# A change to a kernel

A Trainium2 kernel in raw Bass. Each change is traced through the code before it is run; then its result is given, and at the end why.

## The inputs

From the reference program:

~~~python
kernel_name = 'mk_conv_seq_d4_conv_nchw384_r2_b30434'
~~~

The reference program's inputs, by name, type and shape:

~~~text
x: float32 [2, 192, 112, 112]
L0_conv_qkv_w: float32 [192, 576]
L0_conv_proj_w: float32 [192, 192]
L0_conv_proj_b: float32 [192]
L0_conv_ln1_g: float32 [192]
L0_conv_ln1_b: float32 [192]
L0_conv_ln2_g: float32 [192]
L0_conv_ln2_b: float32 [192]
L0_conv_fc1_w: float32 [192, 768]
L0_conv_fc1_b: float32 [768]
L0_conv_fc2_w: float32 [768, 192]
L0_conv_fc2_b: float32 [192]
L1_conv_fusion_w: float32 [192, 384]
L1_conv_fusion_b: float32 [192]
L1_conv_ln_w: float32 [192]
L1_conv_ln_b: float32 [192]
L2_conv_dw_w: float32 [192, 1, 7, 7]
L2_conv_dw_b: float32 [192]
L2_conv_ln_w: float32 [192]
L2_conv_ln_b: float32 [192]
L2_conv_w1: float32 [192, 768]
L2_conv_b1: float32 [768]
L2_conv_grn_gamma: float32 [768]
L2_conv_grn_beta: float32 [768]
L2_conv_w2: float32 [768, 192]
L2_conv_b2: float32 [192]
L3_conv_w_lk: float32 [192, 1, 13, 13]
L3_conv_w_b0: float32 [192, 1, 5, 5]
L3_conv_w_b1: float32 [192, 1, 7, 7]
L3_conv_w_b2: float32 [192, 1, 7, 7]
L3_conv_w_b3: float32 [192, 1, 3, 3]
L3_conv_w_b4: float32 [192, 1, 3, 3]
L3_conv_w_b5: float32 [192, 1, 3, 3]
L3_conv_bn_gamma: float32 [7, 192]
L3_conv_bn_beta: float32 [7, 192]
L3_conv_bn_mean: float32 [7, 192]
L3_conv_bn_var: float32 [7, 192]
~~~

## The kernel

This version passes the check below. Parts that the changes do not touch are left out, as marked.

~~~python
import concourse.bass as bass
from concourse import mybir
from contextlib import ExitStack
F32 = mybir.dt.float32
ALU = mybir.AluOpType
ACT = mybir.ActivationFunctionType
AX = mybir.AxisListType
C = 192
KC = 2
CH = C // KC
HID = 4 * C
MC = HID // 128
IMG, BY, BX = 2, 14, 7
HW = 112
PER = BY * BX
NB = IMG * PER
NS = IMG * BY
NH, HD = 8, 24
ROW = HW * 8
KW = 13
GP = 40
GROWS = 32
GSZ = GROWS * GP
GRUN = 24 * GP
# ... lines 25 to 27 left out
WRAPC = 6
class Step:
    def __init__(self, g, j, unroll):
        self.g, self.j, self.unroll = g, j, unroll
    def back(self, lag):
        return Step(self.g, self.j - lag, self.unroll)
# ... lines 34 to 39 stand in the diff
    def reached(self, k):
        return not self.fixed or self.n >= k
    def inside(self, count):
        return not self.fixed or 0 <= self.n < count
    def buf(self, ring):
        return self.j % ring
    def turn(self, ring):
        return self.g * (self.unroll // ring) + self.j // ring
# ... lines 48 to 56 left out
def at_hand(eng, value):
    return value if isinstance(value, int) else eng.snap(eng.to_reg(value))
def view(ap, dims, shift=0):
    return bass.AP(ap.tensor, ap.offset + shift, [list(ap.ap[0])] + [list(d) for d in dims])
def at(ap, i):
    return ap[:, bass.ds(i, 1)].rearrange("p o c -> p (o c)")
class Scope:
    def __init__(self, nc, tag, stack):
        self.nc, self.tag, self.stack = nc, tag, stack
    def sb(self, name, shape):
        return self.stack.enter_context(self.nc.sbuf_tensor(f"{self.tag}_{name}", shape, F32))
# ... lines 68 to 71 left out
def prepare(nc, a, d, stack):
# ... lines 73 to 76 left out
    wt = [s.sb(f"taps{i}", [CH, KC, k, k]) for i, k in enumerate(side)]
    w7 = s.sb("taps7", [CH, KC, 7, 7])
    bn = s.sb("bn", [CH, 4, KC, 7])
    merged = s.sb("merged", [CH, KC, KW, KW])
    inv = s.sb("inv", [CH, KC, 7])
    half = s.sb("half", [CH, KC, 7])
    shift = s.sb("shift", [CH, KC, 7])
    bias = s.sb("bias", [CH, KC])
    zrow = s.sb("zrow", [CH, KC, HW])
    padded = [[s.sb(f"pad{i}{h}", [CH, KC, GSZ]) for h in range(2)] for i in range(2)]
    loaded, var_ok, inv_ok, zeroed, built, biased, stored, chain, cleared = (
        s.sem(x) for x in ("loaded", "var_ok", "inv_ok", "zeroed", "built", "biased", "stored", "chain", "cleared"))
    nload = len(taps) + 1 + 4
    with nc.Block() as block:
        @block.sync
        def _(sp):
            for t, name in zip(wt, taps):
                sp.dma_start(t[:, :, :, :], a["L3_conv_" + name].rearrange("(k p) o y x -> p k (o y) x", k=KC)).then_inc(loaded, 16)
            sp.dma_start(w7[:, :, :, :], a["L2_conv_dw_w"].rearrange("(k p) o y x -> p k (o y) x", k=KC)).then_inc(loaded, 16)
            for i, name in enumerate(("gamma", "beta", "mean", "var")):
                sp.dma_start(bn[:, i, :, :], a["L3_conv_bn_" + name].rearrange("(k p) j -> p k j", k=KC)).then_inc(loaded, 16)
# ... lines 98 to 109 left out
        def _(pool):
# ... lines 111 to 115 left out
            pool.wait_ge(loaded, 16 * nload)
            nc.gpsimd.tensor_scalar(bn[:, 3], bn[:, 3], 1e-5, None, ALU.add).then_inc(var_ok, 1)
# ... lines 118 to 121 left out
        def _(dve):
# ... lines 123 to 127 left out
            dve.wait_ge(loaded, 16 * nload)
            dve.wait_ge(inv_ok, 1)
            dve.wait_ge(cleared, 5)
            then(nc.vector.tensor_tensor(inv[:, :, :], inv[:, :, :], bn[:, 0], ALU.mult))
            then(nc.vector.tensor_tensor(shift[:, :, :], inv[:, :, :], bn[:, 2], ALU.mult))
            then(nc.vector.tensor_tensor(shift[:, :, :], bn[:, 1], shift[:, :, :], ALU.subtract))
            nc.vector.reduce_sum(bias[:, :], shift[:, :, :], AX.X).then_inc(biased, 1)
            for k in range(KC):
                then(nc.vector.tensor_scalar(merged[:, k], wt[0][:, k], inv[:, k, 0:1], None, ALU.mult))
                for j in range(1, 7):
                    lo, st = KW // 2 - side[j] // 2 * dilation[j], dilation[j]
                    sub = merged[:, k, lo:KW - lo:st, lo:KW - lo:st]
                    then(nc.vector.scalar_tensor_tensor(sub, wt[j][:, k], inv[:, k, j:j + 1], sub, ALU.mult, ALU.add))
            for i, (src, side_i) in enumerate(((w7, 7), (merged, KW))):
                off = (KW - side_i) // 2
                for h in range(2):
                    for k in range(KC):
                        rows = padded[i][h][:, k, :].rearrange("p (r g) -> p r g", g=GP)[:, GR0 + off:GR0 + off + side_i]
                        then(nc.vector.tensor_copy(rows[:, :, GC0[h] + off:GC0[h] + off + side_i], src[:, k]))
                        if h:
                            n = WRAPC - off
                            then(nc.vector.tensor_copy(rows[:, :, GWRAP + off:GWRAP + off + n], src[:, k, :, 0:n]))
            nc.vector.nop().then_inc(built, 1)
def attention(nc, a, d, X, PS, stack):
    s = Scope(nc, "att", stack)
    XR, XB = 4, 12
    wqk = s.sb("wqk", [CH, KC, 4, 4, 32])
    wv = s.sb("wv", [CH, KC, C])
    wp = s.sb("wp", [CH, KC, C])
    gb = s.sb("gb", [CH, 2, KC])
    pb = s.sb("pb", [128, C])
    ident = s.sb("ident", [128, 128])
    x = s.sb("x", [128, XR, C])
    st = s.sb("st", [128, 2, 6])
    mv = s.sb("mv", [128, 4, 2])
    ve = s.sb("ve", [128, 2])
    rs = s.sb("rs", [128, 4])
    mhalf = s.sb("mhalf", [128, 1])
    xn = s.sb("xn", [128, 2, C])
# ... lines 167 to 176 stand in the diff
    ot = s.sb("ot", [CH, 2, KC, 128])
# ... lines 178 to 195 stand in the diff
            nc.sync.dma_start(wv[:, :, :], a["L0_conv_qkv_w"].rearrange("(k p) n -> p k n", k=KC)[:, :, 2 * C:3 * C]).then_inc(wloaded, 16)
            nc.sync.dma_start(wp[:, :, :], a["L0_conv_proj_w"].rearrange("(k p) n -> p k n", k=KC)).then_inc(wloaded, 16)
            nc.sync.dma_start(gb[:, 0, :], a["L0_conv_ln1_g"].rearrange("(k p) -> p k", k=KC)).then_inc(wloaded, 16)
            nc.sync.dma_start(gb[:, 1, :], a["L0_conv_ln1_b"].rearrange("(k p) -> p k", k=KC)).then_inc(wloaded, 16)
            nc.sync.dma_start(pb[:, :], a["L0_conv_proj_b"].partition_broadcast(128)).then_inc(wloaded, 16)
            sp.wait_ge(ready, 1)
            for k in range(KC):
                for ch in range(4):
                    src = a["L0_conv_qkv_w"][k * CH:(k + 1) * CH, ch * CH:(ch + 1) * CH].rearrange("p (h e) -> p h e", e=HD)
                    nc.sync.dma_start(wqk[:, k, ch, :, 0:HD], src).then_inc(wloaded, 16)
            def body(t):
                if t.reached(XR):
                    sp.wait_ge(q["xn_ready"], t.n - XR + 1)
                    sp.wait_ge(q["xpb_ready"], t.n - XR + 1)
                sp.dma_start(x[:, t.buf(XR), :], d["x"][bass.ds(t.n, 1)].rearrange("o p c -> (o p) c")).then_inc(loaded[t.buf(XR)], 16)
            run_steps(sp, NB, U, HEAD, 0, body)
        @block.gpsimd
        def _(pool):
            nc.gpsimd.memset(wqk[:, :, :, :, :], 0.0).then_inc(ready, 1)
            nc.gpsimd.memset(mhalf[:, :], -0.5).then_inc(ready, 1)
            nc.gpsimd.memset(ident[:, :], 0.0).then_inc(ready, 1)
            nc.gpsimd.memset(vbd[:, :, :, :, :, :], 0.0).then_inc(ready, 1)
            pool.wait_ge(ready, 4)
            nc.gpsimd.affine_select(out=ident[:, :], in_=ident[:, :], compare_op=ALU.not_equal, fill=1.0, base=0,
                                    pattern=[[-1, 128]], channel_multiplier=1).then_inc(ready, 1)
            pool.wait_ge(wloaded, 16 * 13)
            def body(t):
                if t.inside(NB):
                    reached = at_hand(pool, t.n + 1)
                    pool.wait_ge(ready, READY)
                    pool.wait_ge(q["aggr"], reached)
                    nc.gpsimd.tensor_scalar(ve[:, t.buf(2):t.buf(2) + 1], mv[:, t.buf(4), 1:2], 1e-5, None, ALU.add).then_inc(q["var_ok"], 1)
                    pool.wait_ge(q["var_ok"], t.n + 1)
                    if t.reached(4):
                        pool.wait_ge(q["xn_ready"], t.n - 3)
                    nc.gpsimd.tensor_tensor(rs[:, t.buf(4):t.buf(4) + 1], ve[:, t.buf(2):t.buf(2) + 1], mhalf[:, :], ALU.pow).then_inc(q["rstd"], 1)
                    if t.reached(XB):
                        pool.wait_ge(q["resid"], t.n - XB + 1)
                    nc.gpsimd.tensor_tensor(xpb[:, t.buf(XB), :], x[:, t.buf(XR), :], pb[:, :], ALU.add).then_inc(q["xpb_ready"], 1)
            run_steps(pool, NB, U, HEAD, 0, body)
# ... lines 236 to 260 stand in the diff
                    s4 = psS.rearrange("p h (e m) -> p h e m", e=2)
                    nc.vector.reduce_max(mx[:, b.buf(2), :].rearrange("p (h e) -> p h e", e=2), s4, AX.X).then_inc(q["max"], 1)
                    dve.wait_ge(q["max"], b.n + 1)
                    if b.reached(2):
# ... lines 265 to 277 stand in the diff
                    nc.vector.reciprocal(ri[:, b.buf(2), :].rearrange("p (h e o) -> p h e o", e=2, o=1), o4[:, :, :, HD:HD + 1]).then_inc(q["recip"], 1)
                    dve.wait_ge(q["recip"], b.n + 1)
                    if b.reached(2):
# ... lines 281 to 291 stand in the diff
            act.wait_ge(wloaded, 16 * 13)
            act.wait_ge(ready, READY)
            def body(t):
                b = t.back(2)
                if b.inside(NB):
                    act.wait_ge(q["xt"], b.n + 1)
                    if b.reached(2):
                        act.wait_ge(q["v"], b.n - 1)
                    for k in range(KC):
# ... lines 301 to 306 stand in the diff
                    if b.reached(2):
# ... lines 308 to 326 stand in the diff
                        act.wait_ge(q["proj"], b.n - 1)
                    nc.scalar.activation(ot[:, b.buf(2), :, :], psOT.rearrange("p (k n) -> p k n", k=KC), ACT.Identity).then_inc(q["ot_ready"], 1)
            run_steps(act, NB, U, HEAD, LAG, body)
        @block.tensor
        def _(pe):
# ... lines 332 to 383 stand in the diff
                    if b.reached(1):
                        pe.wait_ge(q["qk_ready"], b.n)
                    for ch in range(4):
                        for k in range(KC):
# ... lines 388 to 393 stand in the diff
                        for k in range(KC):
# ... lines 395 to 408 stand in the diff
        self.nc, self.X, self.eps, self.hring = nc, X, eps, hring
        self.w1 = s.sb("w1", [CH, KC, HID])
        self.b1 = s.sb("b1", [128, MC])
        self.gb = s.sb("gb", [CH, 2, KC])
        self.ident = s.sb("ident", [128, 128])
        self.st = s.sb("st", [128, 2, 6])
        self.mv = s.sb("mv", [128, 2, 2])
        self.ve = s.sb("ve", [128, 2])
        self.rs = s.sb("rs", [128, 2])
        self.mhalf = s.sb("mhalf", [128, 1])
        self.xn = s.sb("xn", [128, 2, C])
        self.h = s.sb("h", [CH, 2, KC, 128])
        self.hid = s.sb("hid", [128, hring, MC, 128])
        self.psU = [PS[:, 2 * i:2 * i + 2, :].rearrange("p b n -> p (b n)") for i in range(2)]
        self.psT = PS[0:CH, 4, 0:256]
        self.q = {x: s.sem(x) for x in ("ready", "loaded", "stats", "aggr", "var_ok", "rstd", "xn_ready", "xt", "h_ready", "up", "hid_ready")}
    def load(self, eng, w, b, g, shift):
        for dst, src in ((self.w1[:, :, :], w.rearrange("(k p) n -> p k n", k=KC)), (self.b1[:, :], b.rearrange("(m p) -> p m", m=MC)),
                         (self.gb[:, 0, :], g.rearrange("(k p) -> p k", k=KC)), (self.gb[:, 1, :], shift.rearrange("(k p) -> p k", k=KC))):
            eng.dma_start(dst, src).then_inc(self.q["loaded"], 16)
    def constants(self, pool):
        self.nc.gpsimd.memset(self.mhalf[:, :], -0.5).then_inc(self.q["ready"], 1)
        self.nc.gpsimd.memset(self.ident[:, :], 0.0).then_inc(self.q["ready"], 1)
        pool.wait_ge(self.q["ready"], 2)
        self.nc.gpsimd.affine_select(out=self.ident[:, :], in_=self.ident[:, :], compare_op=ALU.not_equal, fill=1.0, base=0,
                                     pattern=[[-1, 128]], channel_multiplier=1).then_inc(self.q["ready"], 1)
    def wait_weights(self, eng):
        eng.wait_ge(self.q["loaded"], 16 * 4)
        eng.wait_ge(self.q["ready"], 3)
    def stats(self, dve, b):
        nc, q = self.nc, self.q
        nc.vector.bn_stats(out=self.st[:, b.buf(2), :], in_=at(self.X, b.n)).then_inc(q["stats"], 1)
        reached = at_hand(dve, b.n + 1)
        dve.wait_ge(q["ready"], 3)
        dve.wait_ge(q["stats"], reached)
        nc.vector.bn_aggr(out=self.mv[:, b.buf(2), :], in_=self.st[:, b.buf(2), :]).then_inc(q["aggr"], 1)
    def rstd(self, pool, b):
        nc, q = self.nc, self.q
        one = slice(b.buf(2), b.buf(2) + 1)
        reached = at_hand(pool, b.n + 1)
        pool.wait_ge(q["ready"], 3)
        pool.wait_ge(q["aggr"], reached)
        nc.gpsimd.tensor_scalar(self.ve[:, one], self.mv[:, b.buf(2), 1:2], self.eps, None, ALU.add).then_inc(q["var_ok"], 1)
        pool.wait_ge(q["var_ok"], b.n + 1)
        if b.reached(2):
            pool.wait_ge(q["xn_ready"], b.n - 1)
        nc.gpsimd.tensor_tensor(self.rs[:, one], self.ve[:, one], self.mhalf[:, :], ALU.pow).then_inc(q["rstd"], 1)
    def normalize(self, dve, b):
        nc, q = self.nc, self.q
        dve.wait_ge(q["rstd"], b.n + 1)
        if b.reached(2):
            dve.wait_ge(q["xt"], b.n - 1)
        nc.vector.tensor_scalar(self.xn[:, b.buf(2), :], at(self.X, b.n), self.mv[:, b.buf(2), 0:1], self.rs[:, b.buf(2):b.buf(2) + 1],
                                ALU.subtract, ALU.mult).then_inc(q["xn_ready"], 1)
    def transpose(self, pe, b):
        nc, q = self.nc, self.q
        pe.wait_ge(q["xn_ready"], b.n + 1)
        if b.reached(1):
            pe.wait_ge(q["h_ready"], b.n)
        for k in range(KC):
            last = nc.tensor.transpose(self.psT[:, k * 128:(k + 1) * 128], self.xn[:, b.buf(2), k * CH:(k + 1) * CH], self.ident[:, :])
        last.then_inc(q["xt"], 1)
    def gain(self, act, b):
        nc, q = self.nc, self.q
        act.wait_ge(q["xt"], b.n + 1)
        if b.reached(2):
            act.wait_ge(q["up"], b.n - 1)
        for k in range(KC):
            last = nc.scalar.activation(self.h[:, b.buf(2), k, :], self.psT[:, k * 128:(k + 1) * 128], ACT.Identity,
                                        bias=self.gb[:, 1, k:k + 1], scale=self.gb[:, 0, k:k + 1])
        last.then_inc(q["h_ready"], 1)
    def up(self, pe, b):
        nc, q = self.nc, self.q
        pe.wait_ge(q["h_ready"], b.n + 1)
# ... lines 483 to 496 left out
def mlp(nc, a, d, X, PS, stack):
    s = Scope(nc, "mlp", stack)
    n = NormUp(nc, s, X, PS, 1e-5, 2)
    w2 = s.sb("w2", [128, MC, C])
    b2 = s.sb("b2", [128, C])
    ab = s.sb("ab", [128, 2, C])
    x1 = s.sb("x1", [128, 2, C])
    strip = s.sb("strip", [CH, 2, KC, 8, HW])
    psD = [PS[:, 6 + i, 0:C] for i in range(2)]
# ... lines 506 to 512 stand in the diff
            n.load(sp, a["L0_conv_fc1_w"], a["L0_conv_fc1_b"], a["L0_conv_ln2_g"], a["L0_conv_ln2_b"])
            sp.dma_start(w2[:, :, :], a["L0_conv_fc2_w"].rearrange("(m p) n -> p m n", m=MC)).then_inc(q["w2loaded"], 16)
            sp.dma_start(b2[:, :], a["L0_conv_fc2_b"].partition_broadcast(128)).then_inc(q["w2loaded"], 16)
            for img in range(IMG):
                with sp.Fori(0, BY // 2) as g:
# ... lines 518 to 523 left out
                sp.wait_ge(stored[j], 16 * (NS // 2))
        @block.gpsimd
        def _(pool):
            n.constants(pool)
            pool.wait_ge(q["w2loaded"], 32)
            def body(t):
# ... lines 530 to 541 stand in the diff
                    pool.wait_ge(q["x1_ready"], reached)
                    nc.gpsimd.tensor_copy(at(X, b.n), x1[:, b.buf(2), :]).then_inc(q["kept"], 1)
            run_steps(pool, NB, U, HEAD, LAG, body)
        @block.vector
        def _(dve):
            def body(t):
                b = t.back(1)
                if b.inside(NB):
# ... lines 550 to 556 stand in the diff
                    if b.reached(2):
                        dve.wait_ge(q["x1t"], b.n - 1)
                        dve.wait_ge(q["kept"], b.n - 1)
                    nc.vector.tensor_tensor(x1[:, b.buf(2), :], psD[b.buf(2)], ab[:, b.buf(2), :], ALU.add).then_inc(q["x1_ready"], 1)
            run_steps(dve, NB, U, HEAD, LAG, body)
        @block.scalar
# ... lines 563 to 569 stand in the diff
                        act.wait_ge(stored[b.buf(2 * BX) // BX], b.turn(2 * BX) * 16)
                    for k in range(KC):
                        dst = strip[:, b.buf(2 * BX) // BX, k, :, b.buf(BX) * 16:b.buf(BX) * 16 + 16].rearrange("p r (w c) -> p w r c", w=2)
                        last = nc.scalar.activation(dst, psT1[:, k * 128:(k + 1) * 128].rearrange("p (w r c) -> p w r c", w=2, r=8), ACT.Identity)
                    last.then_inc(q["strip_ready"], 1)
                b = t.back(2)
                if b.inside(NB):
                    n.gain(act, b)
                b = t.back(3)
                if b.inside(NB):
                    if b.reached(2):
                        act.wait_ge(q["down"], b.n - 1)
                    n.gelu(act, b, [[1, 128]], [[1, 128]])
            run_steps(act, NB, U, HEAD, LAG, body)
        @block.tensor
        def _(pe):
# ... lines 586 to 592 stand in the diff
                        pe.wait_ge(q["strip_ready"], b.n)
                    for k in range(KC):
                        last = nc.tensor.transpose(psT1[:, k * 128:(k + 1) * 128], x1[:, b.buf(2), k * CH:(k + 1) * CH], n.ident[:, :])
                    last.then_inc(q["x1t"], 1)
# ... lines 597 to 603 stand in the diff
                        pe.wait_ge(q["x1_ready"], b.n - 1)
                    for m in range(MC):
                        last = nc.tensor.matmul(psD[b.buf(2)], n.hid[:, b.buf(2), m, :], w2[:, m, :], start=(m == 0), stop=(m == MC - 1))
                    last.then_inc(q["down"], 1)
                b = t.back(3)
                if b.inside(NB):
                    n.up(pe, b)
            run_steps(pe, NB, U, HEAD, LAG, body)
def sobel(nc, a, d, X, PS, stack):
    s = Scope(nc, "sobel", stack)
    wf = s.sb("wf", [CH, 2 * KC, C])
    row = s.sb("row", [128, 3, C])
    xin = s.sb("xin", [CH, KC, 10, HW + 2])
    dx = s.sb("dx", [CH, 10, HW])
    sx = s.sb("sx", [CH, 8, HW])
    sm = s.sb("sm", [CH, 2, 10, HW])
    edge = s.sb("edge", [CH, 2 * KC, BX, 128])
    f = s.sb("f", [128, BX, C])
    st = s.sb("st", [128, BX, 6])
    mv = s.sb("mv", [128, BX, 2])
    ve = s.sb("ve", [128, BX])
    rs = s.sb("rs", [128, BX])
    mhalf = s.sb("mhalf", [128, BX])
    loaded = s.sems("loaded", KC)
    q = {x: s.sem(x) for x in ("wloaded", "ready", "dx", "sm1", "sm2", "sx1", "sx2", "sy", "fused", "f", "stats", "aggr", "var_ok",
                               "rstd", "scaled", "normed", "gelu", "added", "stored")}
    U, HEAD, LAG = 2, 2, 1
    def psF(t, j):
        return PS[:, 4 * t.buf(2) + j // 2, j % 2 * 256:j % 2 * 256 + C]
# ... lines 633 to 636 left out
    with nc.Block() as block:
        @block.sync
        def _(sp):
            sp.dma_start(wf[:, :, :], a["L1_conv_fusion_wT"].rearrange("(k p) n -> p k n", p=CH)).then_inc(q["wloaded"], 16)
            for i, name in enumerate(("fusion_b", "ln_w", "ln_b")):
                sp.dma_start(row[:, i, :], a["L1_conv_" + name].partition_broadcast(128)).then_inc(q["wloaded"], 16)
            sp.wait_ge(q["ready"], 2)
            def load(t, img, r):
                for k in range(KC):
# ... lines 646 to 648 left out
                    sp.dma_start(xin[:, k, :, 1:HW + 1], d["x1"][img, k * CH:(k + 1) * CH, r, :]).then_inc(loaded[k], 16)
            def store(t):
                sp.wait_ge(q["added"], t.n + 1)
                sp.dma_start(d["x2"][bass.ds(t.n * BX, BX)].rearrange("b p c -> p b c"), X[:, bass.ds(t.n * BX, BX), :]).then_inc(q["stored"], 16)
            for img in range(IMG):
                for j in range(2):
                    t = Step(0, img * BY + j, 1)
                    load(t, img, slice(8 * j, 8 * j + 10))
                    if t.reached(2):
                        store(t.back(2))
# ... lines 659 to 665 left out
        def _(pool):
            nc.gpsimd.memset(xin[:, :, :, 0:HW + 2:HW + 1], 0.0).then_inc(q["ready"], 1)
            nc.gpsimd.memset(mhalf[:, :], -0.5).then_inc(q["ready"], 1)
            pool.wait_ge(q["ready"], 2)
            def body(t):
                if t.inside(NS):
                    for k in range(KC):
# ... lines 673 to 675 left out
                        nc.gpsimd.tensor_tensor(sm[:, one], sm[:, one], xin[:, k, :, 2:HW + 2], ALU.add).then_inc(q["sm2"], 1)
# ... lines 677 to 679 left out
                        nc.gpsimd.tensor_tensor(in_blocks(KC + k), rows8(sm[:, one, 2:10, :]), rows8(sm[:, one, 0:8, :]), ALU.subtract).then_inc(q["sy"], 1)
                b = t.back(1)
                if b.inside(NS):
                    reached = at_hand(pool, b.n * BX + BX)
                    pool.wait_ge(q["ready"], 2)
                    pool.wait_ge(q["aggr"], reached)
                    nc.gpsimd.tensor_scalar(ve[:, :], mv[:, :, 1], 1e-5, None, ALU.add).then_inc(q["var_ok"], 1)
                    pool.wait_ge(q["var_ok"], b.n + 1)
                    nc.gpsimd.tensor_tensor(rs[:, :], ve[:, :], mhalf[:, :], ALU.pow).then_inc(q["rstd"], 1)
                    pool.wait_ge(q["gelu"], b.n + 1)
                    strip = X[:, bass.ds(b.n * BX, BX), :]
                    nc.gpsimd.tensor_tensor(strip, strip, f[:, :, :], ALU.add).then_inc(q["added"], 1)
            run_steps(pool, NS, U, HEAD, LAG, body)
        @block.vector
        def _(dve):
            dve.wait_ge(q["ready"], 2)
            dve.wait_ge(q["wloaded"], 64)
            def body(t):
                if t.inside(NS):
                    for k in range(KC):
                        b = t.n * KC + k
                        one = (t.j * KC + k) % 2
                        dve.wait_ge(loaded[k], t.n * 16 + 16)
                        if t.reached(1):
                            dve.wait_ge(q["sy"], b - 1)
                        nc.vector.scalar_tensor_tensor(sm[:, one], xin[:, k, :, 1:HW + 1], 2.0, xin[:, k, :, 0:HW], ALU.mult, ALU.add).then_inc(q["sm1"], 1)
                        if t.reached(1) or k:
                            dve.wait_ge(q["sx2"], b)
                        nc.vector.tensor_tensor(dx[:, :, :], xin[:, k, :, 2:HW + 2], xin[:, k, :, 0:HW], ALU.subtract).then_inc(q["dx"], 1)
                        dve.wait_ge(q["dx"], b + 1)
                        nc.vector.scalar_tensor_tensor(sx[:, :, :], dx[:, 1:9, :], 2.0, dx[:, 0:8, :], ALU.mult, ALU.add).then_inc(q["sx1"], 1)
# ... lines 711 to 713 left out
                        nc.vector.tensor_tensor(in_blocks(k), rows8(sx[:, :, :]), rows8(dx[:, 2:10, :]), ALU.add).then_inc(q["sx2"], 1)
                b = t.back(1)
                if b.inside(NS):
                    if b.reached(1):
                        dve.wait_ge(q["added"], b.n)
                    for j in range(BX):
                        if j % 2 == 0:
                            dve.wait_ge(q["fused"], b.n * BX + min(j + 2, BX))
                        nc.vector.tensor_tensor(f[:, j, :], psF(b, j), row[:, 0, :], ALU.add).then_inc(q["f"], 1)
                    for j in range(BX):
                        dve.wait_ge(q["f"], b.n * BX + j + 1)
                        nc.vector.bn_stats(out=st[:, j, :], in_=f[:, j, :]).then_inc(q["stats"], 1)
                    for j in range(BX):
                        reached = at_hand(dve, b.n * BX + j + 1)
                        dve.wait_ge(q["ready"], 2)
                        dve.wait_ge(q["stats"], reached)
                        nc.vector.bn_aggr(out=mv[:, j, :], in_=st[:, j, :]).then_inc(q["aggr"], 1)
                    for j in range(BX):
                        if j == 0:
                            dve.wait_ge(q["aggr"], b.n * BX + BX)
                        nc.vector.scalar_tensor_tensor(f[:, j, :], f[:, j, :], mv[:, j, 0:1], row[:, 1, :], ALU.subtract, ALU.mult).then_inc(q["scaled"], 1)
                    dve.wait_ge(q["rstd"], b.n + 1)
                    for j in range(BX):
                        dve.wait_ge(q["scaled"], b.n * BX + j + 1)
                        nc.vector.scalar_tensor_tensor(f[:, j, :], f[:, j, :], rs[:, j:j + 1], row[:, 2, :], ALU.mult, ALU.add).then_inc(q["normed"], 1)
            run_steps(dve, NS, U, HEAD, LAG, body)
        @block.scalar
        def _(act):
# ... lines 742 to 744 left out
            run_steps(act, NS, U, HEAD, 0, body)
        @block.tensor
        def _(pe):
# ... lines 748 to 757 left out
            run_steps(pe, NS, U, HEAD, 0, body)
def depthwise(nc, tag, taps, bias, X, PS, out, stack):
    s = Scope(nc, tag, stack)
    U, HEAD, LAG, R = 4, 8, 2, 2
# ... lines 762 to 767 left out
    loaded = s.sems("loaded", U)
    q = {x: s.sem(x) for x in ("bloaded", "ready", "mats_a", "mats_b", "xc_ready", "xs_half", "xs_ready", "conv", "result")}
    stored = s.sems("stored", 2)
    def ps(b):
        return PS[:, b.buf(4), 0:NB].rearrange("p (i y x) -> p i y x", i=IMG, y=BY)
    def toeplitz(b, shifted):
        return view(raw[:, b.buf(U), 0:1], [[-GP, 24], [-1, 16]], 23 * GP + 15 + 16 * shifted)
    with nc.Block() as block:
        @block.sync
        def _(sp):
            sp.dma_start(brow[:, :], bias.partition_broadcast(128)).then_inc(q["bloaded"], 16)
            def body(t):
# ... lines 780 to 783 left out
                for h in range(2):
                    src = bass.AP(taps.tensor, taps.offset + h * C * GSZ + b.n * GSZ, [[GP, 8], [1, 8], [1, GRUN]])
                    sp.dma_start(raw[64 * h:64 * h + 64, b.buf(U), :], src).then_inc(loaded[b.buf(U)], 16)
            run_steps(sp, C, U, HEAD, 0, body)
        @block.gpsimd
        def _(pool):
            nc.gpsimd.memset(xs[:, :, :, :], 0.0).then_inc(q["ready"], 1)
            pool.wait_ge(q["ready"], 1)
            def body(t):
                b = t
                reached = at_hand(pool, b.n - R + 1)
                pool.wait_ge(q["ready"], 1)
                if b.reached(R):
                    pool.wait_ge(q["conv"], reached)
                for h in range(2):
                    if h:
                        pool.wait_ge(q["xs_half"], b.n + 1)
                    src = X[64 * h:64 * h + 64, :, bass.ds(b.n, 1)].rearrange("p (y x) o -> p y (x o)", x=BX)
# ... lines 802 to 808 left out
        def _(dve):
            def body(t):
# ... lines 811 to 815 left out
                dve.wait_ge(loaded[b.buf(U)], b.turn(U) * 32 + 32)
# ... lines 817 to 819 left out
        def _(act):
            act.wait_ge(q["bloaded"], 16)
            def body(t):
                b = t
                if b.inside(C):
                    if b.reached(R):
                        act.wait_ge(q["conv"], b.n - R + 1)
                    act.wait_ge(loaded[b.buf(U)], b.turn(U) * 32 + 32)
                    nc.scalar.activation(mats[:, b.buf(R), 1], toeplitz(b, 1), ACT.Identity).then_inc(q["mats_b"], 1)
                b = t.back(2)
                if b.inside(C):
                    act.wait_ge(q["conv"], b.n + 1)
                    src = PS[:, b.buf(4), 0:NB]
                    if out is None:
                        dst = X[:, :, bass.ds(b.n, 1)].rearrange("p b o -> p (b o)")
                    else:
                        dst = res[:, b.buf(2 * U) // U, b.buf(U), :]
                        if b.reached(2 * U) and b.buf(U) == 0:
                            act.wait_ge(stored[b.buf(2 * U) // U], b.turn(2 * U) * 16)
                    nc.scalar.activation(dst, src, ACT.Identity, bias=brow[:, bass.ds(b.n, 1)]).then_inc(q["result"], 1)
# ... lines 840 to 847 left out
        def _(pe):
            def body(t):
# ... lines 850 to 856 left out
                src = (xc[:, b.buf(R)], xs[:, b.buf(R)].rearrange("p (i y) x -> p i y x", i=IMG))
# ... lines 858 to 863 left out
def hidden(nc, a, d, X, PS, gain2, cvec, stack):
# ... lines 865 to 871 left out
    U, HEAD, LAG = 4, 8, 4
    with nc.Block() as block:
# ... lines 874 to 883 left out
        def _(pool):
            n.constants(pool)
            def body(t):
# ... lines 887 to 889 left out
                if b.inside(NB):
# ... lines 891 to 894 left out
                    nc.gpsimd.tensor_tensor(sq[:, b.buf(2)], hb, hb, ALU.mult).then_inc(q["sq"], 1)
            run_steps(pool, NB, U, HEAD, LAG, body)
        @block.vector
        def _(dve):
            def body(t):
# ... lines 900 to 905 left out
                if b.inside(NB):
                    dve.wait_ge(q["sq"], b.n + 1)
                    nc.vector.reduce_sum(at(ss, b.n), sq[:, b.buf(2)], AX.X).then_inc(q["ss"], 1)
            run_steps(dve, NB, U, HEAD, LAG, body)
        @block.scalar
        def _(act):
            n.wait_weights(act)
            def body(t):
# ... lines 914 to 917 left out
                if b.inside(NB):
                    if b.reached(HR):
                        act.wait_ge(stored[b.buf(HR)], b.turn(HR) * 16)
# ... lines 921 to 943 left out
    scale = s.sb("scale", [128, IMG, MC])
    psM = PS[:, 0, 0:IMG * MC]
    psC = PS[:, 1, 0:C]
    g = {x: s.sem("grn_" + x) for x in ("loaded", "ready", "tot", "gx", "sums", "chain", "beta", "const")}
    with nc.Block() as block:
        @block.sync
        def _(sp):
            sp.dma_start(w2[:, :, :], a["L2_conv_w2"].rearrange("(m p) n -> p m n", m=MC)).then_inc(g["loaded"], 16)
            sp.dma_start(gbv[:, 0, :], a["L2_conv_grn_gamma"].rearrange("(m p) -> p m", m=MC)).then_inc(g["loaded"], 16)
            sp.dma_start(gbv[:, 1, :], a["L2_conv_grn_beta"].rearrange("(m p) -> p m", m=MC)).then_inc(g["loaded"], 16)
            sp.dma_start(b2[:, :], a["L2_conv_b2"].partition_broadcast(128)).then_inc(g["loaded"], 16)
        @block.gpsimd
        def _(pool):
            nc.gpsimd.memset(ones[:, :], 1.0).then_inc(g["ready"], 1)
            nc.gpsimd.memset(phalf[:, :, :], 0.5).then_inc(g["ready"], 1)
            pool.wait_ge(g["ready"], 2)
# ... lines 960 to 962 left out
        def _(pe):
            pe.wait_ge(g["gx"], 1)
            nc.tensor.matmul(psM, ones[:, :], gx[:, :, :].rearrange("p i m -> p (i m)"), start=True, stop=True).then_inc(g["sums"], 1)
            pe.wait_ge(g["loaded"], 64)
# ... lines 967 to 971 left out
        def _(dve):
# ... lines 973 to 977 left out
            nc.vector.reduce_sum(tot[:, :, :], ss[:, :, :].rearrange("p (i n) m -> p i m n", i=IMG), AX.X).then_inc(g["tot"], 1)
            dve.wait_ge(g["loaded"], 64)
# ... lines 980 to 992 left out
def project(nc, a, d, X, PS, gain2, cvec, stack):
    s = Scope(nc, "down", stack)
    R = BX
# ... lines 996 to 998 left out
    q = {x: s.sem(x) for x in ("resid", "down", "out")}
    with nc.Block() as block:
# ... lines 1001 to 1011 left out
        def _(pool):
            def body(b):
                pool.wait_ge(xloaded[b.buf(R)], b.turn(R) * 16 + 16)
                nc.gpsimd.tensor_tensor(x2[:, b.buf(R), :], x2[:, b.buf(R), :], cvec[:, :], ALU.add).then_inc(q["resid"], 1)
            run_steps(pool, NB, R, R, 0, body)
        @block.vector
        def _(dve):
            def body(b):
                dve.wait_ge(q["resid"], b.n + 1)
                dve.wait_ge(q["down"], b.n + 1)
                nc.vector.tensor_tensor(at(X, b.n), PS[:, b.buf(R), 0:C], x2[:, b.buf(R), :], ALU.add).then_inc(q["out"], 1)
            run_steps(dve, NB, R, R, 0, body)
        @block.tensor
        def _(pe):
            for img in range(IMG):
                def body(b):
                    b = Step(b.g, b.j + img * PER, R)
                    pe.wait_ge(hloaded[b.buf(R)], b.turn(R) * 16 + 16)
# ... lines 1030 to 1035 left out
def build(nc, a, out):
# ... lines 1037 to 1040 left out
    d["taps"] = nc.dram_tensor("scratch_taps", [2, 2, C, GSZ], F32, kind="Internal").ap()
# ... lines 1042 to 1045 left out
    with ExitStack() as whole:
        whole.enter_context(nc.allow_non_contiguous_dma(reason="vectors of 192 to 768 elements, once"))
        X = whole.enter_context(nc.sbuf_tensor("X", [128, NB, C], F32))
        PS = whole.enter_context(nc.psum_tensor("PS", [128, 8, 512], F32))
# ... lines 1050 to 1088 left out
~~~

## The check

Each version is built for the chip and then run in the instruction-level simulator with its race detector on. The run must end, and the outputs must be finite and agree with the reference within bounds. A version can fail by a data race, a semaphore race, a deadlock, NaN or inf, wrong values, a read of memory that it has not written, or a refusal by the build. The simulator fills memory that was never written with NaN and refuses most reads of bytes that still belong to an earlier tile.

## Change 1, to the kernel above

~~~diff
--- before.py
+++ after.py
@@ -34,6 +34,8 @@
     @property
     def n(self):
         return self.g * self.unroll + self.j
+    def upto(self, k):
+        return min(self.n + k, NB) if self.fixed else self.n + k
     @property
     def fixed(self):
         return isinstance(self.g, int)
@@ -167,10 +169,10 @@
     xpb = s.sb("xpb", [128, XB, C])
     h = s.sb("h", [CH, 2, KC, 2, 2, 64])
     qk = s.sb("qk", [128, 2, 4, 128])
-    vbd = s.sb("vbd", [128, 4, 2, 4, 2, HD + 1])
+    vbd = s.sb("vbd", [128, 6, 2, 4, 2, HD + 1])
     mx = s.sb("mx", [128, 2, NH])
     sd = s.sb("sd", [128, 2, 512])
-    p = s.sb("p", [128, 2, 512])
+    p = s.sb("p", [128, 4, 512])
     pt = s.sb("pt", [128, 2, 4, 128])
     ri = s.sb("ri", [128, 2, NH])
     o = s.sb("o", [128, 2, C])
@@ -178,18 +180,18 @@
     psS = PS[:, 0:4, 0:128]
     psPV = PS[:, 0, 128:328]
     psPJ = PS[:, 1, 128:128 + C]
-    psT = PS[0:CH, 4, 0:256]
-    psOT = PS[0:CH, 5, 0:256]
-    psQK = PS[:, 6, :]
-    psV = PS[:, 7, 0:2 * C]
-    psPT = PS[:, 2:4, 128:384]
+    psT = PS[0:CH, 7, 0:256]
+    psOT = PS[0:CH, 7, 256:512]
+    psQK = PS[:, 5, :]
+    psV = PS[:, 6, 0:2 * C]
+    psPT = PS[:, 4, :]
     wloaded, ready, loaded = s.sem("wloaded"), s.sem("ready"), s.sems("loaded", XR)
     names = ("stats", "aggr", "var_ok", "rstd", "xn_ready", "xt", "h_ready", "qk", "qk_ready", "v", "v_ready",
              "scores", "max", "shifted", "probs", "pt", "pt_ready", "pv", "recip", "o_ready", "ot", "ot_ready",
              "proj", "resid", "xpb_ready")
     q = {x: s.sem(x) for x in names}
-    READY = 5 + 4 * 2
-    HEAD, LAG, U = 16, 8, 12
+    READY = 5 + 6 * 2
+    HEAD, LAG, U = 16, 9, 12
     with nc.Block() as block:
         @block.sync
         def _(sp):
@@ -236,25 +238,10 @@
         @block.vector
         def _(dve):
             dve.wait_ge(ready, 5)
-            for b in range(4):
+            for b in range(6):
                 for e in range(2):
                     nc.vector.memset(vbd[64 * e:64 * e + 64, b, :, :, e, HD:HD + 1], 1.0).then_inc(ready, 1)
             def body(t):
-                b = t
-                if b.inside(NB):
-                    dve.wait_ge(loaded[b.buf(XR)], 16 * (b.turn(XR) + 1))
-                    nc.vector.bn_stats(out=st[:, b.buf(2), :], in_=x[:, b.buf(XR), :]).then_inc(q["stats"], 1)
-                    reached = at_hand(dve, b.n + 1)
-                    dve.wait_ge(ready, READY)
-                    dve.wait_ge(q["stats"], reached)
-                    nc.vector.bn_aggr(out=mv[:, b.buf(4), :], in_=st[:, b.buf(2), :]).then_inc(q["aggr"], 1)
-                b = t.back(1)
-                if b.inside(NB):
-                    dve.wait_ge(q["rstd"], b.n + 1)
-                    if b.reached(2):
-                        dve.wait_ge(q["xt"], b.n - 1)
-                    nc.vector.tensor_scalar(xn[:, b.buf(2), :], x[:, b.buf(XR), :], mv[:, b.buf(4), 0:1], rs[:, b.buf(4):b.buf(4) + 1],
-                                            ALU.subtract, ALU.mult).then_inc(q["xn_ready"], 1)
                 b = t.back(4)
                 if b.inside(NB):
                     dve.wait_ge(q["scores"], b.n + 1)
@@ -265,13 +252,12 @@
                         dve.wait_ge(q["probs"], b.n - 1)
                     nc.vector.tensor_tensor(sd[:, b.buf(2), :].rearrange("p (h e m) -> p h e m", h=4, e=2), s4,
                                             view(mx[:, b.buf(2), :], [[2, 4], [1, 2], [0, 64]]), ALU.subtract).then_inc(q["shifted"], 1)
-                b = t.back(5)
-                if b.inside(NB):
-                    dve.wait_ge(q["pt"], b.n + 1)
-                    if b.reached(2):
-                        dve.wait_ge(q["pv"], b.n - 1)
-                    nc.vector.tensor_copy(pt[:, b.buf(2), :, :].rearrange("p (a b) n -> p a (b n)", a=2), psPT).then_inc(q["pt_ready"], 1)
-                b = t.back(6)
+                b = t.back(9)
+                if b.inside(NB):
+                    dve.wait_ge(q["proj"], b.n + 1)
+                    dve.wait_ge(q["xpb_ready"], b.n + 1)
+                    nc.vector.tensor_tensor(at(X, b.n), psPJ, xpb[:, b.buf(XB), :], ALU.add).then_inc(q["resid"], 1)
+                b = t.back(7)
                 if b.inside(NB):
                     dve.wait_ge(q["pv"], b.n + 1)
                     o4 = psPV.rearrange("p (h e c) -> p h e c", h=4, e=2)
@@ -281,11 +267,27 @@
                         dve.wait_ge(q["ot"], b.n - 1)
                     nc.vector.tensor_tensor(o[:, b.buf(2), :].rearrange("p (e h c) -> p h e c", h=4, e=2), o4[:, :, :, 0:HD],
                                             view(ri[:, b.buf(2), :], [[2, 4], [1, 2], [0, HD]]), ALU.mult).then_inc(q["o_ready"], 1)
-                b = t.back(8)
-                if b.inside(NB):
-                    dve.wait_ge(q["proj"], b.n + 1)
-                    dve.wait_ge(q["xpb_ready"], b.n + 1)
-                    nc.vector.tensor_tensor(at(X, b.n), psPJ, xpb[:, b.buf(XB), :], ALU.add).then_inc(q["resid"], 1)
+                b = t.back(6)
+                if b.inside(NB):
+                    dve.wait_ge(q["pt"], b.n + 1)
+                    if b.reached(2):
+                        dve.wait_ge(q["pv"], b.n - 1)
+                    nc.vector.tensor_copy(pt[:, b.buf(2), :, :].rearrange("p h n -> p (h n)"), psPT).then_inc(q["pt_ready"], 1)
+                b = t.back(1)
+                if b.inside(NB):
+                    dve.wait_ge(q["rstd"], b.n + 1)
+                    if b.reached(2):
+                        dve.wait_ge(q["xt"], b.n - 1)
+                    nc.vector.tensor_scalar(xn[:, b.buf(2), :], x[:, b.buf(XR), :], mv[:, b.buf(4), 0:1], rs[:, b.buf(4):b.buf(4) + 1],
+                                            ALU.subtract, ALU.mult).then_inc(q["xn_ready"], 1)
+                b = t
+                if b.inside(NB):
+                    dve.wait_ge(loaded[b.buf(XR)], 16 * (b.turn(XR) + 1))
+                    nc.vector.bn_stats(out=st[:, b.buf(2), :], in_=x[:, b.buf(XR), :]).then_inc(q["stats"], 1)
+                    reached = at_hand(dve, b.n + 1)
+                    dve.wait_ge(ready, READY)
+                    dve.wait_ge(q["stats"], reached)
+                    nc.vector.bn_aggr(out=mv[:, b.buf(4), :], in_=st[:, b.buf(2), :]).then_inc(q["aggr"], 1)
             run_steps(dve, NB, U, HEAD, LAG, body)
         @block.scalar
         def _(act):
@@ -301,6 +303,12 @@
                         last = nc.scalar.activation(h[:, b.buf(2), k, :, :, :], view(psT[:, k * 128:k * 128 + 1], [[64, 2], [0, 2], [1, 64]]),
                                                     ACT.Identity, bias=gb[:, 1, k:k + 1], scale=gb[:, 0, k:k + 1])
                     last.then_inc(q["h_ready"], 1)
+                b = t.back(4)
+                if b.inside(NB):
+                    act.wait_ge(q["shifted"], b.n + 1)
+                    if b.reached(4):
+                        act.wait_ge(q["pt"], b.n - 3)
+                    nc.scalar.activation(p[:, b.buf(4), :], sd[:, b.buf(2), :], ACT.Exp, scale=float(HD) ** -0.5).then_inc(q["probs"], 1)
                 b = t.back(3)
                 if b.inside(NB):
                     act.wait_ge(q["qk"], b.n + 1)
@@ -308,19 +316,13 @@
                         act.wait_ge(q["scores"], b.n - 1)
                     nc.scalar.activation(qk[:, b.buf(2), :, :], psQK.rearrange("p (c n) -> p c n", c=4), ACT.Identity).then_inc(q["qk_ready"], 1)
                     act.wait_ge(q["v"], b.n + 1)
-                    if b.reached(4):
-                        act.wait_ge(q["pv"], b.n - 3)
+                    if b.reached(6):
+                        act.wait_ge(q["pv"], b.n - 5)
                     for e in range(2):
                         src = psV[64 * e:64 * e + 64, :].rearrange("p (w e h c) -> p w e h c", w=2, e=2, h=4)[:, :, e]
-                        last = nc.scalar.activation(vbd[64 * e:64 * e + 64, b.buf(4), :, :, e, 0:HD], src, ACT.Identity)
+                        last = nc.scalar.activation(vbd[64 * e:64 * e + 64, b.buf(6), :, :, e, 0:HD], src, ACT.Identity)
                     last.then_inc(q["v_ready"], 1)
-                b = t.back(4)
-                if b.inside(NB):
-                    act.wait_ge(q["shifted"], b.n + 1)
-                    if b.reached(2):
-                        act.wait_ge(q["pt"], b.n - 1)
-                    nc.scalar.activation(p[:, b.buf(2), :], sd[:, b.buf(2), :], ACT.Exp, scale=float(HD) ** -0.5).then_inc(q["probs"], 1)
-                b = t.back(7)
+                b = t.back(8)
                 if b.inside(NB):
                     act.wait_ge(q["ot"], b.n + 1)
                     if b.reached(2):
@@ -332,52 +334,30 @@
             pe.wait_ge(wloaded, 16 * 13)
             pe.wait_ge(ready, READY)
             def body(t):
-                b = t.back(8)
-                if b.inside(NB):
-                    pe.wait_ge(q["ot_ready"], b.n + 1)
-                    if b.reached(1):
-                        pe.wait_ge(q["resid"], b.n)
-                    for k in range(KC):
-                        last = nc.tensor.matmul(psPJ, ot[:, b.buf(2), k, :], wp[:, k, :], start=(k == 0), stop=(k == KC - 1))
-                    last.then_inc(q["proj"], 1)
-                b = t.back(7)
-                if b.inside(NB):
-                    pe.wait_ge(q["o_ready"], b.n + 1)
-                    if b.reached(1):
-                        pe.wait_ge(q["ot_ready"], b.n)
-                    for k in range(KC):
-                        last = nc.tensor.transpose(psOT[:, k * 128:(k + 1) * 128], o[:, b.buf(2), k * CH:(k + 1) * CH], ident[:, :])
-                    last.then_inc(q["ot"], 1)
-                b = t.back(6)
-                if b.inside(NB):
-                    pe.wait_ge(q["pt_ready"], b.n + 1)
-                    pe.wait_ge(q["v_ready"], b.n + 1)
-                    if b.reached(1):
-                        pe.wait_ge(q["o_ready"], b.n)
-                    for w in range(2):
-                        for hp in range(4):
-                            last = nc.tensor.matmul(psPV[64 * w:64 * w + 64, hp * 50:hp * 50 + 50], pt[:, b.buf(2), hp, 64 * w:64 * w + 64],
-                                                    vbd[:, b.buf(4), w, hp, :, :].rearrange("p e c -> p (e c)"), start=True, stop=True)
-                    last.then_inc(q["pv"], 1)
-                b = t.back(5)
-                if b.inside(NB):
-                    pe.wait_ge(q["probs"], b.n + 1)
-                    if b.reached(1):
-                        pe.wait_ge(q["pt_ready"], b.n)
-                    for hp in range(4):
-                        last = nc.tensor.transpose(psPT[:, hp // 2, hp % 2 * 128:hp % 2 * 128 + 128], p[:, b.buf(2), hp * 128:hp * 128 + 128], ident[:, :])
-                    last.then_inc(q["pt"], 1)
                 b = t.back(4)
                 if b.inside(NB):
                     pe.wait_ge(q["qk_ready"], b.n + 1)
                     if b.reached(1):
                         pe.wait_ge(q["shifted"], b.n)
+                    if b.reached(6):
+                        pe.wait_ge(q["resid"], b.n - 5)
+                        pe.wait_ge(q["o_ready"], b.n - 3)
                     for e in range(2):
                         for w in range(2):
                             for hh in range(4):
                                 rows = qk[32 * hh:32 * hh + HD, b.buf(2), :, 64 * w:64 * w + 64]
                                 last = nc.tensor.matmul(psS[64 * w:64 * w + 64, hh, 64 * e:64 * e + 64], rows[:, e, :], rows[:, 2 + e, :], start=True, stop=True)
                     last.then_inc(q["scores"], 1)
+                b = t.back(2)
+                if b.inside(NB):
+                    pe.wait_ge(q["xn_ready"], b.n + 1)
+                    if b.reached(1):
+                        pe.wait_ge(q["h_ready"], b.n)
+                    if b.reached(7):
+                        pe.wait_ge(q["ot_ready"], b.n - 6)
+                    for k in range(KC):
+                        last = nc.tensor.transpose(psT[:, k * 128:(k + 1) * 128], xn[:, b.buf(2), k * CH:(k + 1) * CH], ident[:, :])
+                    last.then_inc(q["xt"], 1)
                 b = t.back(3)
                 if b.inside(NB):
                     pe.wait_ge(q["h_ready"], b.n + 1)
@@ -388,6 +368,29 @@
                             last = nc.tensor.matmul(psQK[:, ch * 128:(ch + 1) * 128], wqk[:, k, ch, :, :].rearrange("p h e -> p (h e)"),
                                                     h[:, b.buf(2), k, :, 0, :], start=(k == 0), stop=(k == KC - 1))
                     last.then_inc(q["qk"], 1)
+                b = t.back(9)
+                if b.inside(NB):
+                    pe.wait_ge(q["ot_ready"], b.n + 1)
+                    if b.reached(1):
+                        pe.wait_ge(q["resid"], b.n)
+                    pe.wait_ge(q["shifted"], b.upto(6))
+                    for k in range(KC):
+                        last = nc.tensor.matmul(psPJ, ot[:, b.buf(2), k, :], wp[:, k, :], start=(k == 0), stop=(k == KC - 1))
+                    last.then_inc(q["proj"], 1)
+                b = t.back(7)
+                if b.inside(NB):
+                    pe.wait_ge(q["pt_ready"], b.n + 1)
+                    pe.wait_ge(q["v_ready"], b.n + 1)
+                    if b.reached(1):
+                        pe.wait_ge(q["o_ready"], b.n)
+                    pe.wait_ge(q["shifted"], b.upto(4))
+                    for w in range(2):
+                        for hp in range(4):
+                            last = nc.tensor.matmul(psPV[64 * w:64 * w + 64, hp * 50:hp * 50 + 50], pt[:, b.buf(2), hp, 64 * w:64 * w + 64],
+                                                    vbd[:, b.buf(6), w, hp, :, :].rearrange("p e c -> p (e c)"), start=True, stop=True)
+                    last.then_inc(q["pv"], 1)
+                b = t.back(3)
+                if b.inside(NB):
                     if b.reached(1):
                         pe.wait_ge(q["v_ready"], b.n)
                     for w in range(2):
@@ -395,14 +398,23 @@
                             last = nc.tensor.matmul(psV[:, w * C:(w + 1) * C], h[:, b.buf(2), k, w, :, :].rearrange("p e n -> p (e n)"),
                                                     wv[:, k, :], start=(k == 0), stop=(k == KC - 1))
                     last.then_inc(q["v"], 1)
-                b = t.back(2)
-                if b.inside(NB):
-                    pe.wait_ge(q["xn_ready"], b.n + 1)
+                b = t.back(8)
+                if b.inside(NB):
+                    pe.wait_ge(q["o_ready"], b.n + 1)
                     if b.reached(1):
-                        pe.wait_ge(q["h_ready"], b.n)
+                        pe.wait_ge(q["ot_ready"], b.n)
+                    pe.wait_ge(q["h_ready"], b.upto(7))
                     for k in range(KC):
-                        last = nc.tensor.transpose(psT[:, k * 128:(k + 1) * 128], xn[:, b.buf(2), k * CH:(k + 1) * CH], ident[:, :])
-                    last.then_inc(q["xt"], 1)
+                        last = nc.tensor.transpose(psOT[:, k * 128:(k + 1) * 128], o[:, b.buf(2), k * CH:(k + 1) * CH], ident[:, :])
+                    last.then_inc(q["ot"], 1)
+                b = t.back(6)
+                if b.inside(NB):
+                    pe.wait_ge(q["probs"], b.n + 1)
+                    if b.reached(1):
+                        pe.wait_ge(q["pt_ready"], b.n)
+                    for hp in range(4):
+                        last = nc.tensor.transpose(psPT[:, hp * 128:hp * 128 + 128], p[:, b.buf(4), hp * 128:hp * 128 + 128], ident[:, :])
+                    last.then_inc(q["pt"], 1)
             run_steps(pe, NB, U, HEAD, LAG, body)
 class NormUp:
     def __init__(self, nc, s, X, PS, eps, hring):
@@ -506,7 +518,7 @@
     psT1 = PS[0:CH, 5, 0:256]
     q = {x: s.sem(x) for x in ("w2loaded", "ab_ready", "down", "x1_ready", "kept", "x1t", "strip_ready")}
     stored = s.sems("stored", 2)
-    U, HEAD, LAG = 14, 14, 5
+    U, HEAD, LAG = 14, 14, 6
     with nc.Block() as block:
         @block.sync
         def _(sp):
@@ -530,12 +542,12 @@
                 b = t
                 if b.inside(NB):
                     n.rstd(pool, b)
-                b = t.back(3)
+                b = t.back(4)
                 if b.inside(NB):
                     if b.reached(2):
                         pool.wait_ge(q["x1_ready"], b.n - 1)
                     nc.gpsimd.tensor_tensor(ab[:, b.buf(2), :], at(X, b.n), b2[:, :], ALU.add).then_inc(q["ab_ready"], 1)
-                b = t.back(5)
+                b = t.back(6)
                 if b.inside(NB):
                     reached = at_hand(pool, b.n + 1)
                     pool.wait_ge(q["w2loaded"], 32)
@@ -550,7 +562,7 @@
                     n.normalize(dve, b)
                 if t.inside(NB):
                     n.stats(dve, t)
-                b = t.back(4)
+                b = t.back(5)
                 if b.inside(NB):
                     dve.wait_ge(q["down"], b.n + 1)
                     dve.wait_ge(q["ab_ready"], b.n + 1)
@@ -563,7 +575,7 @@
         def _(act):
             n.wait_weights(act)
             def body(t):
-                b = t.back(5)
+                b = t.back(6)
                 if b.inside(NB):
                     act.wait_ge(q["x1t"], b.n + 1)
                     if b.reached(2 * BX) and b.buf(BX) == 0:
@@ -586,7 +598,7 @@
             n.wait_weights(pe)
             pe.wait_ge(q["w2loaded"], 32)
             def body(t):
-                b = t.back(5)
+                b = t.back(6)
                 if b.inside(NB):
                     pe.wait_ge(q["x1_ready"], b.n + 1)
                     if b.reached(1):
@@ -597,7 +609,7 @@
                 b = t.back(2)
                 if b.inside(NB):
                     n.transpose(pe, b)
-                b = t.back(4)
+                b = t.back(5)
                 if b.inside(NB):
                     pe.wait_ge(n.q["hid_ready"], b.n + 1)
                     if b.reached(2):
~~~

### Trace

**1. The hunks, in order.**
- `Step.upto(k)`: `n + k`, clamped to NB (196) when fixed.
- Attention buffers: `vbd` ring 4 to 6, `p` ring 2 to 4.
- PSUM: psPT takes bank 4, psQK bank 5, psV bank 6; psT and psOT share bank 7. psS stays in banks 0-3 (columns 0:128), psPV in bank 0 (128:328), psPJ in bank 1 (128:320).
- `READY` 17, `LAG` 9.
- Vector: six memset rings; stages reordered to lags 4, 9, 7, 6, 1, 0.
- Scalar: lags 2, 4, 3, 8, with `p` and `vbd` waits moved.
- Tensor: lags 4, 2, 3 (qk), 9, 7, 3 (v), 8, 6, with new waits on `resid`, `o_ready`, `ot_ready`, `shifted` and `h_ready`.
- mlp: `LAG` 6; ab lag 4, kept 6, x1 5, strip 6, x1t 6, down 5.

**2. Space.** Attention per partition: wqk 4096, wv and wp 3072, gb 16, pb 768, ident 512, x 3072, the small statistics 108, xn 1536, xpb 9216, h 4096, qk 4096, vbd 9600, mx 64, sd 4096, p 8192, pt 4096, ri 64, o 1536, ot 2048. The sum is 60284. X is 196·192·4 = 150528. Together 210812 of about 212992, so some 2 KiB remain before padding. The allocations of `build` that are left out cannot be counted; the printed ones fit.

**3. Ready count.** The first five increments are four Pool memsets and the `affine_select`. `for b in range(6)` by `for e in range(2)` adds 12, giving 17 = `5 + 6 * 2`. The vector engine issues all of them before any wait on READY. `vbd` rings 4 and 5 are zeroed by the Pool's whole-tile memset, ordered by `dve.wait_ge(ready, 5)`.

**4. Deadlock, middle trip t = 100.** Tensor:
- scores(96) needs qk copy 96 (scalar trip 99), shifted 95, resid 90 and o 92 (vector trip 99).
- xt(98) needs xn 98, h 97 and ot copy 91, all of trip 99.
- proj(91) needs `shifted` 97, that is index 96, from vector trip 100's first stage, fed by scores(96) just issued.
- pv(93) needs the same count, and pt copy 93 from trip 99.
- ot(92) needs `h_ready` 99, index 98, from scalar trip 100's first stage, fed by xt(98) two stages earlier in this trip.
- pt(94) needs probs 94, from trip 98.

Vector: resid(91), o(93) and pt copy(94) follow tensor stages of trip 100 that wait on nothing later. Scalar: exp(96) follows shifted 96, the qk copy follows qk(97), v(97) precedes ot(92). No cycle appears.

**5. The tail.** At t = 204 proj(195) would ask for `shifted` 201; `upto` clamps it to 196, which is reached. In unfixed trips the largest asked value is near 195, provided the loop covers trips 16 to 195; `run_steps` is left out, but 180 = 15·12 fits. Rings 2, 4, 6 and 12 divide U = 12.

**6. Do the longer rings keep their reuse waits?** exp(b) waits `pt` ≥ b-3, so p's former user b-4 has been transposed. The vbd copy waits `pv` ≥ b-5, so user b-6 is finished. h is reused after `v` ≥ b-1; v still follows qk on the tensor engine, so both readers are covered. sd, pt, o and ot keep two buffers and their old waits. These close.

**7. Bank 7.** xt(b) is issued at trip b+2, after ot(b-7) of trip b+1. `if b.reached(7): pe.wait_ge(q["ot_ready"], b.n - 6)` covers exactly that scalar read from its first occurrence, b = 7. In the other direction, ot(b) at trip b+8 follows xt(b+6), and `h_ready` ≥ b+7 covers it. The transposes do not accumulate onto one another.

**8. Bank 1.** proj(b) follows scores(b+5), and `shifted` ≥ b+6 closes that vector read. scores(b) follows proj(b-6), and `resid` ≥ b-5 closes the reverse; the first proj is at trip 9, so the first scores after it is b = 6. `reached(6)` is exact here. The two proj matmuls run with no other start in bank 1 between them.

**9. Bank 0.** pv(b) follows scores(b+3) and waits `shifted` ≥ b+4: closed. In the reverse direction scores(b) follows pv(b-4), so the needed wait is `o_ready` ≥ b-3. It is written, but under the same `if b.reached(6):`. Is that early enough? pv(0) is issued at trip 7, so scores(4) at trip 8 is the first that needs `o_ready` ≥ 1. For b = 4 and b = 5 the condition is false, both steps being fixed in the head.

**10. Does another wait order scores(4) after the read of psPV(0)?** The vector read is trip 7's third stage: `reciprocal`, then the multiply that raises `o_ready`.
- scores(4) waits `qk_ready` 5 and `shifted` 4. shifted(3) is trip 7's first vector stage, before the read.
- The qk copy(4) on the scalar engine follows xt(5), shifted(3), qk(4) and earlier work; none follows o(0).
- Between pv(0) and scores(4) the tensor engine issues v(4), waiting `v_ready` 4, and pt(1), waiting probs 2 and `pt_ready` 1. That pt copy is vector trip 6. ot(-1) and proj(-2) are skipped.
- xt(5) waited `xn_ready` 6, also vector trip 6.

Nothing orders them. The same holds for scores(5) at trip 9 against the read of psPV(1): trip 8 waits for o(0) only. From b = 6 the wait stands.

**11. Weight of that.** The columns are disjoint, so no value is overwritten, but both accesses touch bank 0 over the same quadrants. The Trainium skill's PSUM page says that a TensorE write and a VectorE read of one bank and quadrant at once collide even at disjoint columns. In time, v(4) and pt(1) stand between pv(0) and scores(4), which may let the short vector reads finish first; that is duration, not order.

**12. mlp.** At trip t: down(t-5) needs hid t-5 (scalar t-2) and x1 t-7. gelu(t-3) needs down t-5, issued before up(t-3). x1(t-5) needs x1t and kept t-7 and ab t-5, all from trip t-1. ab(t-4) needs x1 t-6. x1t(t-6) needs x1 t-6. Strip's first reuse at b = 14 still falls in the loop. The stages stay acyclic; `up` is partly left out.

**13. Forecast.** Deadlock, ring reuse, values and printed space close. What stays open is bank 0 for scores 4 and 5, guarded two steps too late by `reached(6)`. A race detector working on order and banks should report it; one that needs overlap in simulated time may not. A bank race is the likelier result.

Verdict before the run: it fails with a data race (chance of passing: 37 in 100).

### Result

The version failed with a data race.

~~~text
PsumBankConflict: PSUM bank conflict (core 0): PE WRITE(PS) and the earlier DVE READ(PS) both use PSUM bank 0, partitions 0-31, and nothing orders them: the earlier instruction is DVE instruction #73 and engine PE is only synchronized with DVE instructions through #71.
Prior Instruction I-738 : DVE TensorTensor wait:S[att_recip]>=1 out=[dt.float32@att_o_set:[[384, 128], [24, 4], [96, 2], [1, 24]]] in=[dt.float32@PS_set+128:[[4096, 128], [25, 8], [1, 24]], dt.float32@att_ri_set:[[16, 128], [1, 8], [0, 24]]] op=AluOpType.mult  update:S[att_o_ready]++1
Current Instruction I-2199 :  PE Matmult wait:S[att_shifted]>=4 out=[dt.float32@PS_set:[[4096, 64], [1, 64]]] in=[dt.float32@att_qk_set+256:[[1024, 24], [1, 64]], dt.float32@att_qk_set:[[1024, 24], [1, 64]]] start_tensor_calc=True stop_tensor_calc=True tile_size=(32, 64) tile_position=(0, 0) 
~~~

## Trying a fix

Steps 9 and 10 found this: the PE Matmult with `att_shifted` >= 4 is scores(4), and DVE #73 is the psPV(0) multiply behind `att_recip` >= 1, while PE is synchronized only through #71. The `o_ready` wait must start at b = 4; `resid` stays at 6.

~~~diff
--- before.py
+++ after.py
@@ -340,7 +340,8 @@
                     if b.reached(1):
                         pe.wait_ge(q["shifted"], b.n)
+                    if b.reached(4):
+                        pe.wait_ge(q["o_ready"], b.n - 3)
                     if b.reached(6):
                         pe.wait_ge(q["resid"], b.n - 5)
-                        pe.wait_ge(q["o_ready"], b.n - 3)
                     for e in range(2):
                         for w in range(2):
~~~

scores(4) and scores(5) now wait for `o_ready` 1 and 2, raised in vector trips 7 and 8 from pv(0) and pv(1), which the tensor engine has already issued, so no cycle arises. Later steps keep the same two waits, and no buffer or count changes. The bank 1 and bank 7 guards start at their first reuse. The remaining risk is a fault hidden behind this one, in the left-out loop driver or in mlp's shifted stages. Chance of passing: 86 in 100.

The patched version passed the check.

The pass fits steps 9 and 10: in the head, `scores(4)` and `scores(5)` wait for `o_ready` 1 and 2, and every unfixed step already carried the wait. The patch cures the fault; the patched version was not run on a chip. It gives up only the unordered start of those two score steps and keeps the rest of the change. The printed guards of banks 1 and 7 show no second place to mend.

## Why change 1 failed

The rule is the checker's: two engines that use one PSUM bank over the same partitions need an order between them.

Before the change, the vector stage at lag 4 waited for the trip's scores before the psPV read at lag 6, and the `pv` and `ot` waits on `o_ready` stood before the next scores. The change reordered both engines, so scores needed its own wait.

A chip is exposed too: the Trainium skill's PSUM page says a TensorE write and a VectorE read in one bank and quadrant collide even at disjoint columns. Whether they overlap in time on a chip was not run.

The trace in hindsight. The forecast was right, and by the real cause; steps 9 and 10 decided it.

Step 4 has one false detail: xt(98) is "two stages earlier in this trip". The order is 4, 2, 3, 9, 7, 3, 8, so it is five stages before ot; the conclusion of no cycle is unaffected.

The result settles step 13's doubt whether the checker "needs overlap in simulated time": it reported missing order. The patched version's pass settles the deadlock, ring, space and mlp doubts for this check. Step 5 rested on the left-out `run_steps`, step 12 partly on the left-out `up`, and step 2 on unseen allocations.

To carry over. When stages that share a PSUM bank are reordered, derive the first-step bound of each added wait from its own pair of stages. If two waits with different first steps share one `reached` condition that has the later bound, the other wait is missing in the head for the steps between the two bounds, and those steps are safe only where something else orders them.
